# A change to a kernel

A Trainium2 kernel in raw Bass. Each change is traced through the code before it is run; then its result is given, and at the end why.

## The inputs

From the reference program:

~~~python
kernel_name = 'mk_pixart_seq_d4_seqx_r4_d05e4d'
~~~

The reference program's inputs, by name, type and shape:

~~~text
x: float32 [2, 1024, 256]
ctx_1024: float32 [2, 64, 256]
cond_1024: float32 [2, 256]
L0_xcond_Wq: float32 [256, 256]
L0_xcond_bq: float32 [256]
L0_xcond_Wkv: float32 [256, 512]
L0_xcond_bkv: float32 [512]
L0_xcond_Wp: float32 [256, 256]
L0_xcond_bp: float32 [256]
L0_xcond_Wss_q: float32 [256, 512]
L0_xcond_bss_q: float32 [512]
L0_xcond_Wss_kv: float32 [256, 512]
L0_xcond_bss_kv: float32 [512]
L1_xcond_ln_gamma: float32 [256]
L1_xcond_ln_beta: float32 [256]
L1_xcond_Wq: float32 [256, 256]
L1_xcond_Wk: float32 [256, 256]
L1_xcond_Wv: float32 [256, 256]
L1_xcond_router_W: float32 [768, 3]
L1_xcond_router_b: float32 [3]
L1_xcond_e_w1: float32 [3, 768, 512]
L1_xcond_e_b1: float32 [3, 512]
L1_xcond_e_w2: float32 [3, 512, 256]
L1_xcond_e_b2: float32 [3, 256]
L1_xcond_gate_w1: float32 [768, 256]
L1_xcond_gate_b1: float32 [256]
L1_xcond_gate_w2: float32 [256, 256]
L1_xcond_gate_b2: float32 [256]
L1_xcond_out_w: float32 [256, 256]
L1_xcond_out_b: float32 [256]
L2_xcond_W_mod: float32 [256, 1536]
L2_xcond_b_mod: float32 [1536]
L2_xcond_W_qkv: float32 [256, 768]
L2_xcond_b_qkv: float32 [768]
L2_xcond_W_proj: float32 [256, 256]
L2_xcond_b_proj: float32 [256]
L2_xcond_W_qc: float32 [256, 256]
L2_xcond_b_qc: float32 [256]
L2_xcond_W_kvc: float32 [256, 512]
L2_xcond_b_kvc: float32 [512]
L2_xcond_W_cproj: float32 [256, 256]
L2_xcond_b_cproj: float32 [256]
L2_xcond_W_mlp1: float32 [256, 1024]
L2_xcond_b_mlp1: float32 [1024]
L2_xcond_W_mlp2: float32 [1024, 256]
L2_xcond_b_mlp2: float32 [256]
L3_xcond_w_ada: float32 [256, 2304]
L3_xcond_b_ada: float32 [2304]
L3_xcond_w_qkv: float32 [256, 768]
L3_xcond_b_qkv: float32 [768]
L3_xcond_w_so: float32 [256, 256]
L3_xcond_b_so: float32 [256]
L3_xcond_w_q: float32 [256, 256]
L3_xcond_b_q: float32 [256]
L3_xcond_w_kv: float32 [256, 512]
L3_xcond_b_kv: float32 [512]
L3_xcond_w_co: float32 [256, 256]
L3_xcond_b_co: float32 [256]
L3_xcond_w_m1: float32 [256, 2048]
L3_xcond_b_m1: float32 [2048]
L3_xcond_w_m2: float32 [1024, 256]
L3_xcond_b_m2: float32 [256]
~~~

## The kernel

This version passes the check below. Parts that the changes do not touch are left out, as marked.

~~~python
from contextlib import ExitStack
import numpy as np
import concourse.bass as bass
import concourse.mybir as mybir
F32 = mybir.dt.float32
F32R = mybir.dt.float32r
ALU = mybir.AluOpType
ACT = mybir.ActivationFunctionType
X = mybir.AxisListType.X
P = 128
D = 256
KC = D // P
B = 2
L = 1024
T = L // P
NB = 2
TB = T // NB
BLK = TB * P
H = 16
HD = D // H
HC = P // HD
S = 64
SHIFT = 64
E = 3
RH = 512
MC = E * RH // P
HID = 1024
NC_HID = HID // P
TOPK = 16
VS = HD + 1
# ... lines 31 to 46 left out
C_COND, C_B2 = 118, 122
N_COL = 128
# ... lines 49 to 55 stand in the diff
N_FIRST = N_SPR + 2 * 16
N_FILL = N_SPR // 2 + 2 * 16
N_MROW = 2 * 16
UNITS = H * T
LEAD = 14
N_RA = 9 * 16
N_UNIT = T * KC
N_CU = NB * KC
# ... lines 64 to 66 left out
N_ROW = 8
R_G_A, R_G_SA, R_G_CA, R_BP0, R_B_A, R_BCP, R_B_SA, R_B_CA = range(N_ROW)
# ... lines 69 to 71 left out
TAIL_KEY = 2 * TAIL + turns_before(UNITS)
def key_entries(p, half):
    return 2 * max(0, 2 * T * p + T * half + 10 - LEAD) + 2 * p + half + 1
def key_bank(n):
    k = n - TAIL_KEY
    spare = [4 + (TAIL_KEY + i + 2) % 3 for i in range(3)] + [1, 3]
# ... lines 78 to 83 left out
def bursts_at_end(n):
    first = (NP - 1) * T
    return {2 * first + 2: (first - 1,), 2 * first + 4: (), 2 * first + 6: (first, first + 1)}.get(n, (n // 2 - 2,))
def build(nc, out, g):
    es = ExitStack()
    with es:
# ... lines 90 to 93 left out
        def keep(name, shape, dt=F32):
            size = int(np.prod(shape[1:])) * 4
            o = top[0]
            top[0] = o + (size + 31) // 32 * 32
            return at(name, shape, dt, o)
# ... lines 99 to 104 left out
        ident = keep("ident", [P, P])
        head_mask = keep("head_mask", [P, HC])
        ones_ctx = keep("ones_ctx", [P, 32])
        ones_win = keep("ones_win", [P, 2, 32])
        ones_pair = keep("ones_pair", [P, 2 * HD])
        parity = keep("parity", [P, 2])
        minus_max = keep("minus_max", [P, KC, P])
        mxw = keep("mxw", [P, T, P])
        bk3 = keep("bk3", [P, 2, KC])
        minus_half = keep("minus_half", [P, TB])
        sel_r = keep("sel_r", [P, E, P], F32R)
        vb2 = keep("vb2", [P, D])
        vb3 = keep("vb3", [P, D])
        rb = keep("rb", [P, E])
        colT = keep("colT", [P, N_COL])
        mod2 = keep("mod2", [P, B, N_MC])
        kT2 = keep("kT2", [P, 3, KC, B, S])
        v_ctx2 = keep("v_ctx2", [P, B, 3, HC, 32])
        kw2 = keep("kw2", [P, B, KC, S + E])
# ... lines 124 to 130 left out
        hT = keep("hT", [P, NB, KC, BLK])
# ... lines 132 to 140 left out
        mxT = keep("mxT", [2 * T, 2, P], F32R)
        filler = keep("filler", [P, BLK], F32R)
        row_of = keep("row_of", [P, B * N_ROW], F32R)
        row_hl = keep("row_hl", [P, D], F32R)
        fr = keep("fr", [P, 2, TB, 4])
# ... lines 146 to 150 left out
        RF = region(48 * 1024)
        assert top[0] <= nc.sbuf_usable_end, (top[0], nc.sbuf_usable_end)
        K1 = 1024
        def weights(start, items):
# ... lines 155 to 164 left out
        (wproj, wqc, wcp, wm1, wm2, wqkv3, wso, wq3, wco), e1 = weights(RC1, [
            ("wproj", [P, KC, D]), ("wqc", [P, KC, D]), ("wcp", [P, KC, D]), ("wm1", [P, KC, HID]),
            ("wm2", [P, NC_HID, D]), ("wqkv3", [P, KC, 3 * D]), ("wso", [P, KC, D]), ("wq3", [P, KC, D]),
            ("wco", [P, KC, D])])
# ... lines 169 to 186 left out
        xhat = at("xhat", [P, T, D], F32, RF)
# ... lines 188 to 190 left out
        oT = at("oT", [P, NB, KC, BLK], F32, RF + 8 * K1)
# ... lines 192 to 226 left out
        v2 = at("v2", [P, T, H * VS + HD], F32, RC2 + 12 * K1)
        pt = at("pt", [P, 8, L], F32, RF + 16 * K1)
        full = [hT[:, :, qk, :] for qk in range(2)]
        accS = at("accS", [P, 2, BLK], F32, RF + 8 * K1)
# ... lines 231 to 247 left out
        ps = es.enter_context(nc.psum_tensor("ps", [P, 8, 512], F32))
# ... lines 249 to 256 left out
        ln_turned, hT_ready = sem("ln_turned"), sem("hT_ready")
        q_done, qT_ready = sem("q_done"), sem("qT_ready")
        kblk_ready, kpair_ready, cm_ready, cm_read, cm_turned, maxT_ready, cs_ready, cs_exp, csum_done, cpv_done, co_ready = (sem(n) for n in (
            "kblk_ready", "kpair_ready", "cm_ready", "cm_read", "cm_turned", "maxT_ready", "cs_ready", "cs_exp", "csum_done", "cpv_done", "co_ready"))
        ts_ready, ts_read, top_marked, top_sub, top_exp, top_ready, tp_turned, tpT_ready, tpv_done, to_ready, to_turned, toT_ready = (sem(n) for n in (
# ... lines 262 to 271 left out
        ot_turned, passed = sem("ot_turned"), sem("passed")
# ... lines 273 to 281 left out
        ring_ready, ring_read, hi_ready, lo_ready, full_done, full_ready = (sem(n) for n in (
            "ring_ready", "ring_read", "hi_ready", "lo_ready", "full_done", "full_ready"))
        st_ready, st_read, pv2_done, acc_read, mt_ready = (sem(n) for n in (
# ... lines 285 to 290 left out
        wt_ready, wt_read, wm_turned, maxW_ready, ws_ready, wp_exp, wpv_done, wo_ready = (sem(n) for n in (
# ... lines 292 to 396 left out
        def _(pe):
# ... lines 398 to 502 left out
            for c in range(KC):
                ins = pe.transpose(ps[0:64, 0, c * P:(c + 1) * P], s_cols[:, c, :], ident[:, :])
            ins.then_inc(set_pe, 1)
            pe.wait_ge(set_dve, 8)
            for b in range(B):
                v_ctx, kw = v_ctx2[:, b, :, :, :], kw2[:, b, :, :]
# ... lines 509 to 520 stand in the diff
                    linear(bank, w, 0, hT[:, k], (hT_ready, b * 2 * N_HT + 2 * (ln_i + k))).then_inc(q_done, 1)
                    linear(bank + 1, w, 1, hT[:, k]).then_inc(q_done, 1)
                def residual(i, k, bank=None, whole=False):
                    bank = 4 * k if bank is None else bank
                    for c in range(KC):
                        if not whole or c == 0:
                            pe.wait_ge(yT_ready, b * 12 + 2 * (2 * YT_ORDER[i] + k) + (KC if whole else c + 1))
                        for t in range(TB):
                            turned = yT7[:, c, :] if (i, k) == (7, 1) else yT[:, k, c, :]
                            ins = pe.transpose(ps[:, bank + t // 2, t % 2 * D + c * P:t % 2 * D + (c + 1) * P],
# ... lines 531 to 547 stand in the diff
                def context_attention(i, norm, col, wq, step, w):
                    t0, h0, u0 = b * T + T // 2 * i, b * 2 * NB + NB * i, b * 2 * N_CU + N_CU * i
                    def token_scores(j):
                        if j % 2:
                            pe.wait_ge(cm_read, t0 + j)
# ... lines 553 to 559 left out
                    def turn_maxima(k):
                        pe.wait_ge(cm_read, t0 + 2 * (k + 1))
# ... lines 562 to 579 left out
                    def sums(u):
                        bank = (4, 6, 4, 0)[u]
                        pe.wait_ge(cs_exp, 2 * (u0 + u) + 2)
                        if u == 0:
                            pe.wait_ge(cm_read, t0 + T // 2)
                        if u == 2:
                            pe.wait_ge(co_ready, u0 + 1)
# ... lines 587 to 593 left out
                        ins.then_inc(cpv_done, 1)
                    led = i == 0 and b > 0
# ... lines 596 to 612 stand in the diff
                        linear(6, wq, 0, hT[:, 1], (hT_ready, b * 2 * N_HT + 2 * (col + 1))).then_inc(q_done, 1)
                        pe.wait_ge(x_final, b * NB)
# ... lines 615 to 620 stand in the diff
                    if led:
                        token_scores(1)
# ... lines 623 to 635 left out
                    sums(2)
                    values(2)
# ... lines 638 to 645 stand in the diff
                pe.wait_ge(ra_ld, b * N_RA + N_RA)
                n0, j0 = b * 2 * MC, b * 2 * E
                def evidence_scores(k):
                    pe.wait_ge(hT_ready, b * 2 * N_HT + 2 * (2 + k + 1))
# ... lines 650 to 670 left out
                def logits(k, tiles=range(TB)):
# ... lines 672 to 674 left out
                    for t in tiles:
                        rows, cols = slice(t * P, (t + 1) * P), slice(MC * P + D, MC * P + D + E)
# ... lines 677 to 714 left out
                def hidden_tokens(n):
# ... lines 716 to 720 left out
                    cols = slice(m % 4 * P, (m % 4 + 1) * P)
# ... lines 722 to 822 left out
                uses, keys = [0], [0]
# ... lines 824 to 841 left out
                def query_scores(p, u):
                    bank = take()
                    if p == 0:
                        for e in range(2):
                            r, t, half = slice(64 * e, 64 * e + 3 * HD), u // T * TB + u % TB, u % T // TB
# ... lines 847 to 855 left out
                def turn_maxima(p, half):
                    bank = take_key()
                    pe.wait_ge(mt_ready, b * 2 * NP + 2 * p + half + 1)
                    pe.transpose(ps[0:2 * T, bank, 0:P], mhl[:, p % 2, half, :, :, :].rearrange("p e i t -> p (e i t)").bitcast(F32), ident[:, :]).then_inc(st_ready, 1)
                def key_scores(p, u, i):
                    half, e, kc = u // T, u % 2, 2 * (u % T // 2) + i
                    r = slice(64 * e, 64 * e + KA)
                    bank = take_key()
                    entry_of[2 * T * p + u] = keys[0]
                    pe.matmul(ps[:, bank, :], kx[r, p % 4, kc * P:(kc + 1) * P], qx[r, p % 4, half * 512:(half + 1) * 512],
                              start=True, stop=True).then_inc(st_ready, 1)
                def weigh_values(w, i):
                    p, half, kc = w // T, w % T // TB, 2 * (w % TB) + i
                    pe.wait_ge(st_read, b * N_KEY + entry_of[2 * w + 1])
# ... lines 870 to 890 stand in the diff
                values(1, (0,))
                pe.wait_ge(v2_clear, b + 1)
                first = N_SPR // 2
                loads = {1: 3 * b * N_SPR + N_SPR, 2: 2 * b * N_SPR + N_SPR, 3: b * (first + 2 * N_SPR) + first + N_SPR, 4: 3 * b * N_SPR + 2 * N_SPR,
                         5: 2 * b * N_SPR + 2 * N_SPR, 6: b * (first + 2 * N_SPR) + first + 2 * N_SPR, 7: 3 * b * N_SPR + 3 * N_SPR}
                for n in range(-LEAD, TAIL):
                    (p, u), m = divmod(n, 2 * T), n + LEAD
                    q, at_m = divmod(m, 2 * T)
                    if n >= 0:
                        if n == 0:
                            pe.wait_ge(gates_ready, b + 1)
                        elif n == 1:
                            pe.wait_ge(full_ready, b * 4 + 4)
                        elif n == 6 * T:
                            pe.wait_ge(fill_ld, b * N_FILL + N_FILL)
                        if u % T == 0:
                            pe.wait_ge(mrow_ld[u // T], (b * NP + p + 1) * N_MROW)
# ... lines 908 to 923 left out
                    elif m == 6:
                        pe.wait_ge(full_ready, b * 4 + 1)
# ... lines 926 to 931 left out
                    elif m == 9:
                        pe.wait_ge(st_read, b * N_KEY + 1)
# ... lines 934 to 936 left out
                    elif m == 11:
                        full_step(7, left)
                        pe.wait_ge(v_ready, b * 3 + 2)
                        for j in range(3):
                            o = N_ROW * b + R_G_A + j
                            ins = pe.matmul(ps[:, 4 + j // 2, j % 2 * D:(j % 2 + 1) * D], row_of[:, o:o + 1].broadcast_to([P, P]), row_hl[:, :], start=True, stop=True)
# ... lines 943 to 953 stand in the diff
                    if at_m == 9 and 1 <= q < NP:
                        turn_maxima(q, 0)
                    elif at_m == 1 and 1 <= q <= NP:
                        turn_maxima(q - 1, 1)
                    if u == 13 and p >= 1:
                        finish(p - 1)
                for n in range(TAIL, UNITS, 2):
                    p, u = divmod(n, 2 * T)
                    if u % T == 0:
                        pe.wait_ge(mrow_ld[u // T], (b * NP + p + 1) * N_MROW)
# ... lines 964 to 966 left out
                    for w in bursts_at_end(n):
                        for i in range(2):
# ... lines 969 to 992 stand in the diff
                def hidden_features(k, m, terms=TERMS):
                    for wp, sp in terms:
# ... lines 995 to 1031 left out
                u0 = b * N_UNIT
# ... lines 1033 to 1097 left out
                t0 = b * T
# ... lines 1099 to 1133 left out
                for u in range(N_UNIT):
                    window_scores(u)
# ... lines 1136 to 1142 stand in the diff
                        window_tokens(u + 9, 1)
                    if u == 7:
# ... lines 1145 to 1147 left out
                    elif u == 12:
                        query(2, 0, 14, wq3, bank=0)
# ... lines 1150 to 1152 left out
                def top_turn(t):
                    pe.wait_ge(top_ready, t0 + t + 1)
                    if t:
                        pe.wait_ge(toT_ready, t0 + t)
                    for half in range(2):
                        if half and t:
                            pe.wait_ge(to_ready, t0 + t)
# ... lines 1160 to 1173 left out
                def up(n):
                    k, m = n // NC_HID, n % NC_HID
                    def halves(terms, inc, each=False, first=True):
                        for i in range(2):
                            if n and first:
                                pe.wait_ge(h3_read, 2 * (n0 + n) - 1 + i)
                            for wp, part in terms:
                                src = hTlo[:, k] if part else hs3[k]
# ... lines 1182 to 1196 left out
                def down(n):
# ... lines 1198 to 1203 left out
                    for j in range(KC):
                        cols = slice(j * P, (j + 1) * P)
                        for i, (w, part) in enumerate(((hi[:, cols], prod_hi), (w3b_lo[:, m, cols], prod_hi), (hi[:, cols], prod_lo))):
                            ins = pe.matmul(ps[:, 6 * (1 - k) + j, :], w, part[k][:, m % 4, :],
                                            start=m == 0 and i == 0, stop=m == NC_HID - 1 and i == 2)
# ... lines 1209 to 1215 stand in the diff
                    if t:
                        top_scores(t + 2)
                        keep_busy(5, 4)
                        top_turn_outputs(t - 1)
                        keep_busy(5, 10)
                    top_turn(t)
                    top_values(t)
                    if t == 0:
                        keep_busy(6, 5)
                        ln(6, 1)
                        keep_busy(6, 4)
# ... lines 1227 to 1233 stand in the diff
                top_scores(7)
                top_turn_outputs(4)
                keep_busy(5, 8)
                ln(7, 0, 6)
                keep_busy(5, 8)
# ... lines 1239 to 1252 left out
                top_turn(7)
                down(3)
# ... lines 1255 to 1261 stand in the diff
                ln(7, 1, 2)
                up(7)
# ... lines 1264 to 1289 left out
        def _(act):
            def affine(dst, src, scale, bias):
                return act.activation(dst, src, ACT.Identity, bias=bias, scale=scale)
# ... lines 1293 to 1311 left out
            for bb in range(B):
                for c in range(KC):
                    col = C_COND + bb * KC + c
# ... lines 1315 to 1323 left out
            for e in range(E + 1):
                act.wait_ge(set_pe, 10 + e)
                for bb in range(B):
                    r = slice(S * bb, S * bb + S)
                    if e == 0:
                        act.activation(vw2[r, bb, MC * P + D:MC * P + D + E], ps[r, 7, D:D + E], ACT.Copy)
                        ins = act.activation(vw2[r, bb, MC * P:MC * P + D], ps[r, 7, 0:D], ACT.Copy)
                    else:
                        ins = act.activation(vw2[r, bb, (e - 1) * RH:e * RH], ps[r, 3 + e, :], ACT.Copy)
                ins.then_inc(set_act, 1)
# ... lines 1334 to 1347 stand in the diff
                        for c in range(KC):
                            evict(high(c), c).then_inc(hs2_hi if i == 4 else hs3_hi, 1)
                    for c in range(KC):
                        evict(hT[:, k, c, :], c).then_inc(hT_ready, 1)
                    if i == 1:
                        for c in range(KC):
                            ins = evict(high(c), c)
                        ins.then_inc(hs1_hi, 1)
                def query(i, k, col, bank=None, b=b):
                    bank = 4 * k + 2 if bank is None else bank
                    for c in range(KC):
                        act.wait_ge(q_done, b * 4 * N_Q + 2 * (2 * i + k) + c + 1)
                        ins = affine(qT[:, k, c, :], ps[:, bank + c, :], 1.0, colT[:, col + c:col + c + 1])
                    ins.then_inc(qT_ready, 1)
                def residual(k, bank, scale, bias, dst=yT):
                    for c in range(KC):
                        affine(dst[:, c, :] if dst is yT7 else dst[:, k, c, :], ps[:, bank + c, :], mod[:, scale + c:scale + c + 1],
                               bias[:, c:c + 1]).then_inc(yT_ready, 1)
                def context_attention(i, norm, norm_cols, col, next_ln, cols):
                    h0, u0 = b * 2 * NB + NB * i, b * 2 * N_CU + N_CU * i
                    def maxima(k):
                        act.wait_ge(cm_turned, h0 + k + 1)
                        act.activation(maxT[:, k, :], ps[:, 6 * k, :], ACT.Copy).then_inc(maxT_ready, 1)
                    def exp(u):
                        act.wait_ge(cs_ready, u0 + u + 1)
                        if u >= 2:
                            act.wait_ge(cpv_done, u0 + u - 1)
                        for r in range(0, 4, 2):
                            act.activation(ctxT[:, u % 2, r:r + 2, :], ps[:, r:r + 2, :], ACT.Exp, scale=QK_SCALE).then_inc(cs_exp, 1)
# ... lines 1377 to 1384 stand in the diff
                    exp(0)
                    exp(1)
# ... lines 1387 to 1392 stand in the diff
                    act.wait_ge(p1_sub, b * NB + k + 1)
                    act.activation(p1[:, k, :, 0, :], p1[:, k, :, 0, :], ACT.Exp, scale=L1_SCALE).then_inc(p1_exp, 1)
                def evidence_turned(k):
                    act.wait_ge(p1_turned, b * NB + k + 1)
                    act.activation(p1T[:, k, :], ps[:, 2 + 3 * k, :], ACT.Copy).then_inc(p1T_hi, 1)
                def logits_exp(k):
                    act.wait_ge(lg_sub, b * NB + k + 1)
                    act.activation(lg[:, :, 0:E], lg[:, :, 0:E], ACT.Exp).then_inc(lg_exp, 1)
# ... lines 1401 to 1439 left out
                u0 = b * N_RING
                keys, turned = [0], {}
                def high_part(qk, k, bank):
                    col = (C_BQ2, C_BK2)[qk]
                    affine(dense[2 * qk][:, k * BLK:(k + 1) * BLK], ps[:, bank, :], 1.0, colT[:, col:col + 1]).then_inc(hi_ready, 1)
# ... lines 1445 to 1448 left out
                def next_key():
                    n = keys[0]
                    keys[0] += 1
                    act.wait_ge(st_ready, b * N_KEY + n + 1)
                    return key_bank(n)
                def maximum_rows(half):
                    act.activation(mxT[:, half, :], ps[0:2 * T, next_key(), 0:P], ACT.Copy).then_inc(st_read, 1)
                def probabilities(n, i):
                    bank = next_key()
# ... lines 1458 to 1468 stand in the diff
                act.wait_ge(ring_ready, u0 + 1)
                high_part(1, 1, 1)
                act.wait_ge(ring_ready, u0 + 2)
# ... lines 1472 to 1476 left out
                act.wait_ge(v2_clear, b + 1)
                for j in range(2):
# ... lines 1479 to 1484 stand in the diff
                act.activation(gates[:, 2, :], ps[:, 5, 0:D], ACT.Copy).then_inc(gates_ready, 1)
                act.wait_ge(full_done, b * 6 + 6)
# ... lines 1487 to 1489 left out
                for n in range(-LEAD, UNITS):
                    (p, u), m = divmod(n, 2 * T), n + LEAD
                    q, at_m = divmod(m, 2 * T)
                    if m < UNITS:
                        scored += 1
                    if 0 <= n < TAIL:
                        probabilities(n, 0)
# ... lines 1497 to 1504 stand in the diff
                        maximum_rows(1)
                    if u == 3 and p >= 1:
                        outputs(p - 1)
# ... lines 1508 to 1518 stand in the diff
                    act.wait_ge(done, n0 + k * NC_HID + NC_HID)
                    residual(k, 4 + 2 * k, scale, bias)
# ... lines 1521 to 1546 left out
                u0 = b * N_UNIT
                def window_maxima(k):
                    act.wait_ge(wm_turned, b * NB + k + 1)
                    act.activation(maxW[:, k, :], ps[:, 2 - 2 * k, :], ACT.Copy).then_inc(maxW_ready, 1)
                def window_exp(u):
                    act.wait_ge(ws_ready, u0 + u + 1)
                    if u >= 2:
                        act.wait_ge(wpv_done, u0 + u - 1)
                    act.activation(wprobT[:, u % 2, :, :].rearrange("p (r o) q -> p r (o q)", o=2), ps[:, 4:8, 0:2 * P], ACT.Exp, scale=QK_SCALE).then_inc(wp_exp, 1)
                t0 = b * T
                def top_copy(t):
                    act.wait_ge(ts_ready, t0 + t + 1)
                    if t >= 3:
# ... lines 1560 to 1565 stand in the diff
                    if u == 7:
                        window_maxima(1)
                    elif u == 11:
                        ln(6, 0, (mod, M3_SC_CA, M3_SH_CA), 0)
                    elif u == 12:
                        query(2, 0, C_BQ3C, 0)
                    elif u == 13:
                        top_copy(0)
                def exp(t):
                    act.wait_ge(top_sub, t0 + t + 1)
                    act.activation(prob3[:, (t + 2) % 3, :], prob3[:, (t + 2) % 3, :], ACT.Exp, scale=QK_SCALE).then_inc(top_exp, 1)
                def turned(t):
                    for half in range(2):
                        act.wait_ge(tp_turned, 2 * t0 + 2 * t + half + 1)
                        if t >= 2:
                            act.wait_ge(tpv_done, t0 + t - 1)
                        act.activation(probT[:, t % 2, 4 * half:4 * half + 4, :], ps[:, 2 + half, :].rearrange("p (j q) -> p j q", q=P), ACT.Copy).then_inc(tpT_ready, 1)
                def outputs3(t):
                    act.wait_ge(to_turned, t0 + t + 1)
                    act.activation(oT[:, t // TB, :, t % TB * P:(t % TB + 1) * P], ps[:, 2, 0:D].rearrange("p (c q) -> p c q", c=KC), ACT.Copy).then_inc(toT_ready, 1)
                def hidden(n):
# ... lines 1587 to 1592 left out
                    col = C_BM13 + NC_HID + m
# ... lines 1594 to 1665 left out
        def _(dve):
            steps = [0]
            def link(ins):
                steps[0] += 1
                ins.then_inc(dve_step, 1)
                dve.wait_ge(dve_step, steps[0])
# ... lines 1672 to 1718 left out
            def statistics(b, i, k):
                o = TB * ((2 * b + k) % 3)
                for t in range(TB):
                    ins = dve.bn_stats(st[:, k, t, :], x[:, o + t, :])
                link(ins)
                for t in range(TB):
                    ins = dve.bn_aggr(mv[:, k, t, :], st[:, k, t, :])
                link(ins)
                dve.tensor_scalar(ve[:, k, :], mv[:, k, :, 1], EPS5 if i < 2 else EPS6, None, ALU.add).then_inc(ve_ready, 1)
            def normalise(b, i, k):
                o = TB * ((2 * b + k) % 3)
                dve.wait_ge(rstd_ready, b * 2 * N_LN + 2 * i + k + 1)
                for t in range(TB):
                    dve.tensor_scalar(xhat[:, TB * k + t, :], x[:, o + t, :], mv[:, k, t, 0:1], rstd[:, k, t:t + 1], ALU.subtract, ALU.mult).then_inc(xhat_ready, 1)
# ... lines 1733 to 1790 left out
            statistics(0, 0, 1)
# ... lines 1792 to 1794 left out
            link(dve.tensor_copy(row_hl[0:64, :], ps[0:64, 0, 0:D]))
            dve.tensor_tensor(row_hl[32:64, :], ps[32:64, 0, 0:D], row_hl[32:64, :].bitcast(F32), ALU.subtract).then_inc(set_dve, 1)
            dve.wait_ge(set_dve, 14)
# ... lines 1798 to 1818 stand in the diff
                                                head_mask[:, :].unsqueeze(2).broadcast_to([P, HC, S]), ALU.mult)
                    dve.tensor_copy(vx[:, :, 0:2 * HD], v_ctx[:, i, :, :])
                    dve.tensor_copy(vx[:, :, 2 * HD:], ones_ctx[:, :].unsqueeze(1).broadcast_to([P, HC, 64 - 2 * HD])).then_inc(kblk_ready, 1)
                def outputs(t, bank, u0, done, turned, ready):
                    dve.wait_ge(done, u0 + t + 1)
                    o = ps[:, bank, :].rearrange("p (j c) -> p j c", j=HC)
                    r = rs[:, t % 2 * H:(t % 2 + 1) * H].rearrange("p (j a) -> p j a", a=2)
                    link(dve.reciprocal(r, o[:, :, 2 * HD:2 * HD + 2]))
                    if t >= 2:
                        dve.wait_ge(turned, u0 + t - 1)
                    dve.tensor_tensor(o_tok[:, t % 2, :].rearrange("p (j a d) -> p j a d", j=HC, a=2), o[:, :, 0:2 * HD].rearrange("p j (a d) -> p j a d", a=2),
                                      r.unsqueeze(3).broadcast_to([P, HC, 2, HD]), ALU.mult).then_inc(ready, 1)
                def context_attention(i, step):
                    t0, u0 = b * T + T // 2 * i, b * 2 * N_CU + N_CU * i
                    def maximum(j):
                        dve.wait_ge(cm_ready, t0 + j + 1)
# ... lines 1835 to 1893 left out
                n0, j0 = b * NB * MC, b * 2 * E
# ... lines 1895 to 1900 left out
                def add_expert(j):
# ... lines 1902 to 1906 left out
                    for c in range(KC):
                        col = C_B2 + KC * e + c
# ... lines 1909 to 1980 left out
                def low_part(qk, k, bank):
                    dve.wait_ge(hi_ready, b * 6 + (1, 2, 4, 3)[2 * k + qk])
                    col, r = (C_BQ2, C_BK2)[qk], slice(k * BLK, (k + 1) * BLK)
# ... lines 1984 to 1989 left out
                u0 = b * N_RING
                uses = [0]
                def place():
                    n = uses[0]
                    uses[0] += 1
                    dve.wait_ge(ring_ready, u0 + n + 1)
                    return ps[:, 2 * (n % 2):2 * (n % 2) + 2, :]
                def query_maximum(p, u):
                    if p == 0:
                        dst = mmq[:, u % T // TB, :, u % TB]
                        return dve.tensor_reduce(dst, place(), X, ALU.max).then_inc(ring_read, 1)
                    e, t = 1 - u % 2, u // 2
                    return dve.tensor_reduce(mm[:, p % 2, e, t:t + 1], place().rearrange("p a q -> p (a q)"), X, ALU.max).then_inc(ring_read, 1)
                def maxima(p, half):
                    dve.wait_ge(ring_read, u0 + uses[0])
                    top = mm[:, p % 2, :, half * TB:(half + 1) * TB]
                    if p == 0:
# ... lines 2007 to 2019 stand in the diff
                low_part(1, 1, 1).then_inc(ring_read, 1)
                place()
                low_part(0, 1, 3).then_inc(ring_read, 1)
                for n in range(-LEAD, UNITS):
                    (p, u), m = divmod(n, 2 * T), n + LEAD
                    q, at_m = divmod(m, 2 * T)
                    if m < UNITS:
                        query_maximum(q, at_m)
                        if at_m % T == T - 1:
# ... lines 2029 to 2038 stand in the diff
                    for c in range(KC):
                        dve.wait_ge(hT_ready, b * 2 * N_HT + 2 * (10 + k) + c + 1)
                        dve.tensor_tensor(hs[:, k, 1, c, :], hT[:, k, c, :], hs[:, k, 0, c, :].bitcast(F32), ALU.subtract).then_inc(hs_lo, 1)
# ... lines 2042 to 2103 left out
                t0 = b * T
# ... lines 2105 to 2145 left out
                def add(k, bank):
# ... lines 2147 to 2203 left out
        def _(pool):
# ... lines 2205 to 2213 left out
            for b in range(B):
                def ln(i, blocks=range(NB)):
                    for k in blocks:
                        pool.wait_ge(ve_ready, b * 2 * N_LN + 2 * i + k + 1)
                        pool.tensor_tensor(rstd[:, k, :], ve[:, k, :], minus_half[:, :], ALU.pow).then_inc(rstd_ready, 1)
# ... lines 2219 to 2237 left out
                def part(qk, part, p, cols, done):
# ... lines 2239 to 2359 left out
                t0 = b * T
# ... lines 2361 to 2394 left out
def constants():
    row = np.arange(P)
# ... lines 2397 to 2403 left out
    for part in range(2):
# ... lines 2405 to 2428 left out
~~~

## The check

Each version is built for the chip and then run in the instruction-level simulator with its race detector on. The run must end, and the outputs must be finite and agree with the reference within bounds. A version can fail by a data race, a semaphore race, a deadlock, NaN or inf, wrong values, a read of memory that it has not written, or a refusal by the build. The simulator fills memory that was never written with NaN and refuses most reads of bytes that still belong to an earlier tile.

## Change 1, to the kernel above

~~~diff
--- before.py
+++ after.py
@@ -49,7 +49,8 @@
 N_LN, N_Q, N_RES = 8, 3, 8
 N_HT = 2 * N_LN + 2
 NP = H // 2
-N_RING = 2 + H * T + NP
+N_RING = 2 + H * T + NP + 1
+N_ACC = NP + 1
 N_KEY = 4 * T * NP + 2 * NP
 KA = 3 * HD + 2
 N_SPR = 12 * 16
@@ -509,12 +510,12 @@
                 def keep_busy(bank, times):
                     for _ in range(times):
                         pe.matmul(ps[:, bank, :], filler[:, 0:P], filler[:, :], start=True, stop=True)
-                def ln(i, k, bank=None, b=b):
+                def ln(i, k, bank=None, b=b, step=1):
                     bank = 4 * k if bank is None else bank
                     for t in range(TB):
                         pe.wait_ge(xhat_ready, b * 2 * N_LN * TB + (2 * i + k) * TB + t + 1)
                         for c in range(KC):
-                            ins = pe.transpose(ps[:, bank + c, t * P:(t + 1) * P], xhat[:, TB * k + t, c * P:(c + 1) * P], ident[:, :])
+                            ins = pe.transpose(ps[:, bank + step * c, t * P:(t + 1) * P], xhat[:, TB * k + t, c * P:(c + 1) * P], ident[:, :])
                     ins.then_inc(ln_turned, 1)
                 def query(i, k, ln_i, w, bank=None, b=b):
                     bank = 4 * k + 2 if bank is None else bank
@@ -531,17 +532,18 @@
                                                turned[:, t * P:(t + 1) * P], ident[:, :])
                             if c == KC - 1 and t % 2:
                                 ins.then_inc(y_turned, 1)
-                def projection(row, k, w, src, bank, sources):
+                def projection(row, k, w, src, banks, sources, steps=range(KC)):
                     column = row_of[:, N_ROW * b + row:N_ROW * b + row + 1].broadcast_to([P, P])
-                    for j in range(TB // 2):
-                        if j == 0 and sources[0] is not None:
-                            pe.wait_ge(*sources[0])
-                        pe.matmul(ps[:, bank + j, :], column, row_hl[:, :].unsqueeze(1).broadcast_to([P, 2, D]), start=True, stop=False)
-                    for c in range(KC):
+                    if steps[0] == 0:
+                        for j in range(TB // 2):
+                            if j == 0 and sources[0] is not None:
+                                pe.wait_ge(*sources[0])
+                            pe.matmul(ps[:, banks[j], :], column, row_hl[:, :].unsqueeze(1).broadcast_to([P, 2, D]), start=True, stop=False)
+                    for c in steps:
                         if sources[c + 1] is not None:
                             pe.wait_ge(*sources[c + 1])
                         for t in range(TB):
-                            ins = pe.matmul(ps[:, bank + t // 2, t % 2 * D:(t % 2 + 1) * D], src[:, k, c, t * P:(t + 1) * P], w[:, c, :],
+                            ins = pe.matmul(ps[:, banks[t // 2], t % 2 * D:(t % 2 + 1) * D], src[:, k, c, t * P:(t + 1) * P], w[:, c, :],
                                             start=False, stop=c == KC - 1 and t % 2 == 1)
                             if c == KC - 1 and t % 2:
                                 ins.then_inc(y_turned, 1)
@@ -596,17 +598,16 @@
                     if not led:
                         if i == 0:
                             pe.wait_ge(set_dve, 14)
-                        if i == 1:
-                            keep_busy(4, 5)
-                        ln(norm, 0)
-                        if i == 1:
-                            keep_busy(4, 2)
                         if i == 0:
+                            ln(norm, 0)
                             pe.wait_ge(wq_ld, 2 * 16)
-                        query(i, 0, col, wq)
-                        if i == 0:
+                            query(i, 0, col, wq)
                             pe.wait_ge(set_act, 7)
-                        ln(norm, 1)
+                            ln(norm, 1)
+                        else:
+                            ln(norm, 0, 0, b, 2)
+                            keep_busy(6, 2)
+                            query(i, 0, col, wq, 6)
                     pe.wait_ge(qT_ready, b * 2 * N_Q + 2 * i + 1)
                     pe.wait_ge(kpair_ready, b * 2 + i + 1)
                     if led:
@@ -615,6 +616,8 @@
                         token_scores(0)
                     else:
                         token_scores(0)
+                        if i == 1:
+                            ln(norm, 1)
                         linear(6, wq, 0, hT[:, 1], (hT_ready, b * 2 * N_HT + 2 * (col + 1))).then_inc(q_done, 1)
                         token_scores(1)
                     linear(7, wq, 1, hT[:, 1]).then_inc(q_done, 1)
@@ -638,8 +641,8 @@
                     sums(3)
                     values(3)
                     row = (R_BP0, R_BCP)[i]
-                    projection(row, 0, w, oT, 2, (None, (co_ready, u0 + 2), None))
-                    projection(row, 1, w, oT, 4 + 2 * i, ((co_ready, u0 + 3 - i), (co_ready, u0 + 3), (co_ready, u0 + 4)))
+                    projection(row, 0, w, oT, (2, 3), (None, (co_ready, u0 + 2), None))
+                    projection(row, 1, w, oT, (4 + 2 * i, 5 + 2 * i), ((co_ready, u0 + 3 - i), (co_ready, u0 + 3), (co_ready, u0 + 4)))
                     keep_busy(6 * (1 - i), 5)
                     ln(step + 1, 0, bank=2 * i)
                 context_attention(0, 0, 0, wq0, 0, wp0)
@@ -870,21 +873,31 @@
                     if w == 2 and i == 0:
                         pe.wait_ge(v_ready, b * 3 + 3)
                     if kc == 0 and half == 0 and p >= 1:
-                        pe.wait_ge(acc_read, b * NP + p)
+                        pe.wait_ge(acc_read, b * N_ACC + p)
+                    bank, first, last = 7, kc == 0 and half == 0, kc == T - 1 and half == 1
+                    if p == NP - 1:
+                        bank, first, last = 7 * (1 - half), kc == 0, kc == T - 1
+                        if first and half == 1:
+                            pe.wait_ge(ring_read, b * N_RING + N_RING - 2)
                     for e in range(2):
                         weights = pt[:, (2 * w + e) % 8, i * BLK:(i + 1) * BLK].rearrange("p (j a c) -> p j a c", a=2, c=P)
                         for part in range(2):
                             o = 32 * (2 * e + part)
-                            ins = pe.matmul(ps[o:o + 32, 7, half * 2 * P:(half + 1) * 2 * P], v2[:, kc, VS * (2 * p + e):VS * (2 * p + e) + 32],
-                                            weights[:, :, part, :], start=kc == 0 and half == 0, stop=kc == T - 1 and half == 1)
+                            ins = pe.matmul(ps[o:o + 32, bank, half * 2 * P:(half + 1) * 2 * P], v2[:, kc, VS * (2 * p + e):VS * (2 * p + e) + 32],
+                                            weights[:, :, part, :], start=first, stop=last)
                     if i == 1:
                         ins.then_inc(pv2_done, 1)
-                def finish(p):
+                def finish(p, half=0, steps=range(TB)):
                     bank = take()
-                    pe.wait_ge(acc_read, b * NP + p + 1)
-                    for j in range(TB):
+                    pe.wait_ge(acc_read, b * N_ACC + p + half + 1)
+                    for j in steps:
                         ins = pe.transpose(ps[:, bank, j * P:(j + 1) * P], accS[:, p % 2, j * P:(j + 1) * P], ident[:, :])
                     ins.then_inc(ring_ready, 1)
+                def turn_outputs(k, banks):
+                    for c in range(KC):
+                        for t in range(TB):
+                            ins = pe.transpose(ps[:, banks[c], t * P:(t + 1) * P], xhat[:, TB * k + t, c * P:(c + 1) * P], ident[:, :])
+                        ins.then_inc(ot_turned, 1)
                 linear(take() + 1, wqk2, KC, hT[:, 1], (hT_ready, b * 2 * N_HT + 10)).then_inc(ring_ready, 1)
                 linear(take() + 1, wqk2, 0, hT[:, 1]).then_inc(ring_ready, 1)
                 full_step(3)
@@ -943,11 +956,11 @@
                         ins.then_inc(gates_spread, 1)
                     elif m == 12:
                         full_step(7, right)
-                    elif m == 13:
-                        pe.wait_ge(full_ready, b * 4 + 3)
                     if n >= 0:
                         key_scores(p, u, 1)
-                    if 13 <= m and n < 4:
+                    if n == 0:
+                        pe.wait_ge(full_ready, b * 4 + 3)
+                    if 0 <= n < 4:
                         keep_busy(7, 2)
                     for i in bursts_of(n):
                         weigh_values(i // 2, i % 2)
@@ -969,24 +982,27 @@
                             weigh_values(w, i)
                     if n == TAIL:
                         turn_maxima(NP - 1, 1)
-                    if u == 12:
+                    if u == 6:
                         finish(p - 1)
-                for w in (UNITS // 2 - 2, UNITS // 2 - 1):
-                    for i in range(2):
-                        weigh_values(w, i)
-                finish(NP - 1)
-                assert uses == [N_RING] and keys == [N_KEY]
-                for k in range(NB):
-                    pe.wait_ge(ring_read, b * N_RING + N_RING)
-                    for c in range(KC):
-                        for t in range(TB):
-                            ins = pe.transpose(ps[:, 4 * k + c, t * P:(t + 1) * P], xhat[:, TB * k + t, c * P:(c + 1) * P], ident[:, :])
-                        ins.then_inc(ot_turned, 1)
+                    elif u == 12:
+                        finish(NP - 1, 0, range(0, 2))
+                    elif u == 14:
+                        pe.wait_ge(ring_read, b * N_RING + N_RING - 1)
+                        turn_outputs(0, (2, 7))
+                for i in range(2):
+                    weigh_values(UNITS // 2 - 2, i)
                 pe.wait_ge(rc1_ld, b * 9 * 16 + 9 * 16)
                 pe.wait_ge(gates_in, b * 3 + 3)
                 h0 = b * 2 * N_HT + 12
-                projection(R_B_A, 0, wproj, hT, 2, (None, (hT_ready, h0 + 1), (hT_ready, h0 + 2)))
-                projection(R_B_A, 1, wproj, hT, 6, (None, (hT_ready, h0 + 3), (hT_ready, h0 + 4)))
+                projection(R_B_A, 0, wproj, hT, (2, 7), ((hT_ready, h0 + 2), None, None), (0,))
+                for i in range(2):
+                    weigh_values(UNITS // 2 - 1, i)
+                projection(R_B_A, 0, wproj, hT, (2, 7), (None, None, None), (1,))
+                finish(NP - 1, 1, range(2, TB))
+                pe.wait_ge(ring_read, b * N_RING + N_RING)
+                turn_outputs(1, (1, 3))
+                projection(R_B_A, 1, wproj, hT, (4, 5), (None, (hT_ready, h0 + 3), (hT_ready, h0 + 4)))
+                assert uses == [N_RING] and keys == [N_KEY]
                 context_attention(1, 3, 8, wqc, 3, wcp)
                 TERMS = ((0, 0), (1, 0), (0, 1))
                 n0 = b * 2 * NC_HID
@@ -1136,7 +1152,7 @@
                     if u + 9 < N_UNIT:
                         window_tokens(u + 9, 0)
                     if u == 9:
-                        projection(R_B_SA, 0, wso, oT, 0, (None, (wo_ready, u0 + N_UNIT // 2), None))
+                        projection(R_B_SA, 0, wso, oT, (0, 1), (None, (wo_ready, u0 + N_UNIT // 2), None))
                     if u:
                         window_values(u - 1)
                     if u + 9 < N_UNIT:
@@ -1209,7 +1225,7 @@
                     ins.then_inc(w32_done, 1)
                 top_scores(1)
                 keep_busy(6, 10)
-                projection(R_B_SA, 1, wso, oT, 4, (None, (wo_ready, u0 + N_UNIT), None))
+                projection(R_B_SA, 1, wso, oT, (4, 5), (None, (wo_ready, u0 + N_UNIT), None))
                 top_scores(2)
                 keep_busy(6, 8)
                 for t in range(TB):
@@ -1227,7 +1243,7 @@
                         query(2, 1, 14, wq3)
                 keep_busy(5, 4)
                 top_turn_outputs(3)
-                projection(R_B_CA, 0, wco, oT, 4, (None, (toT_ready, t0 + TB), None))
+                projection(R_B_CA, 0, wco, oT, (4, 5), (None, (toT_ready, t0 + TB), None))
                 top_scores(6)
                 top_turn(4)
                 top_values(4)
@@ -1255,7 +1271,7 @@
                 top_values(7)
                 down(4)
                 top_turn_outputs(7)
-                projection(R_B_CA, 1, wco, oT, 0, ((ts_read, t0 + T), (toT_ready, t0 + T), None))
+                projection(R_B_CA, 1, wco, oT, (0, 1), ((ts_read, t0 + T), (toT_ready, t0 + T), None))
                 up(5)
                 up(6)
                 down(5)
@@ -1334,14 +1350,14 @@
             act.wait_ge(set_dve, 12)
             for b in range(B):
                 mod = mod2[:, b, :]
-                def ln(i, k, cols, bank=None, b=b):
+                def ln(i, k, cols, bank=None, b=b, step=1):
                     bank = 4 * k if bank is None else bank
                     act.wait_ge(ln_turned, b * 2 * N_LN + 2 * i + k + 1)
                     def evict(dst, c):
                         if cols is None:
-                            return act.activation(dst, ps[:, bank + c, :], ACT.Copy)
+                            return act.activation(dst, ps[:, bank + step * c, :], ACT.Copy)
                         table, scale, bias = cols
-                        return affine(dst, ps[:, bank + c, :], table[:, scale + c:scale + c + 1], table[:, bias + c:bias + c + 1])
+                        return affine(dst, ps[:, bank + step * c, :], table[:, scale + c:scale + c + 1], table[:, bias + c:bias + c + 1])
                     def high(c):
                         return hs1[:, k, c, :] if i == 1 else hs[:, k, 0, c, :] if i == 4 else hs3[k][:, c, :]
                     if i in (4, 7):
@@ -1377,8 +1393,8 @@
                     if i == 0 and b > 0:
                         query(i, 1, col, 6)
                     else:
-                        ln(norm, 0, norm_cols)
-                        query(i, 0, col)
+                        ln(norm, 0, norm_cols, 0, b, 1 + i)
+                        query(i, 0, col, 2 + 4 * i)
                         ln(norm, 1, norm_cols)
                         query(i, 1, col)
                     maxima(0)
@@ -1387,6 +1403,8 @@
                     maxima(1)
                     exp(2)
                     exp(3)
+                    if i == 1:
+                        act.activation(mxT[0:1, 0, 0:1], ident[0:1, 0:1], ACT.Gelu_apprx_tanh)
                     ln(next_ln, 0, cols, 2 * i)
                 context_attention(0, 0, (mod, M_SC_Q, M_SH_Q), C_BQ0, 1, (colT, C_GAMMA, C_BETA))
                 def evidence_exp(k):
@@ -1458,11 +1476,16 @@
                     if n % 2 == 0 and i == 0 and n >= 8:
                         act.wait_ge(pv2_done, b * T * NP + n // 2 - 3)
                     act.activation(pt[:, n % 8, i * 512:(i + 1) * 512], ps[:, bank, :], ACT.Exp, scale=QK_SCALE).then_inc(st_read, 1)
-                def outputs(p):
-                    act.wait_ge(pv2_done, b * T * NP + T * p + T)
+                def outputs(p, half=None):
+                    act.wait_ge(pv2_done, b * T * NP + T * p + (TB if half == 0 else T))
                     if p >= 2:
                         act.wait_ge(ring_ready, u0 + turned[p - 2])
-                    act.activation(accS[:, p % 2, :], ps[:, 7, :], ACT.Copy).then_inc(acc_read, 1)
+                    bank, cols = (7, slice(0, BLK)) if half is None else (7 * (1 - half), slice(half * 2 * P, (half + 1) * 2 * P))
+                    act.activation(accS[:, p % 2, cols], ps[:, bank, cols], ACT.Copy).then_inc(acc_read, 1)
+                def turned_outputs(k, banks):
+                    for c in range(KC):
+                        act.wait_ge(ot_turned, b * NB * KC + k * KC + c + 1)
+                        act.activation(hT[:, k, c, :], ps[:, banks[c], :], ACT.Copy).then_inc(hT_ready, 1)
                 def full_part(qk, k, bank):
                     col = (C_BQ2, C_BK2)[qk] + 1
                     affine(full[qk][:, k, :], ps[:, bank, :], 1.0, colT[:, col:col + 1]).then_inc(full_ready, 1)
@@ -1479,6 +1502,7 @@
                     ins = act.activation(v2[:, TB + 2 * j:TB + 2 * j + 2, 0:H * VS].rearrange("p t (h d) -> p t h d", d=VS)[:, :, :, 0:HD],
                                          ps[:, 4 + j, :].rearrange("p (t h d) -> p t h d", t=2, d=HD), ACT.Copy)
                 ins.then_inc(v_ready, 1)
+                act.activation(mxT[0:1, 0, 0:1], ident[0:1, 0:1], ACT.Exp)
                 maximum_rows(0)
                 act.wait_ge(gates_spread, b + 1)
                 act.activation(gates[:, 0:2, :], ps[:, 4, :].rearrange("p (j n) -> p j n", j=2), ACT.Copy)
@@ -1497,8 +1521,12 @@
                         probabilities(n, 1)
                     elif n >= TAIL and n % 2:
                         for i in range(2):
+                            if n == UNITS - 1 and i == 1:
+                                turned_outputs(0, (2, 7))
                             for unit in (n - 1, n):
                                 probabilities(unit, i)
+                        if n == UNITS - 5:
+                            outputs(NP - 1, 0)
                     if at_m == 9 and 1 <= q < NP:
                         maximum_rows(0)
                     elif at_m == 1 and 1 <= q <= NP:
@@ -1508,11 +1536,8 @@
                     if u == 13 and p >= 1:
                         scored += 1
                         turned[p - 1] = scored
-                outputs(NP - 1)
-                for k in range(NB):
-                    for c in range(KC):
-                        act.wait_ge(ot_turned, b * NB * KC + k * KC + c + 1)
-                        act.activation(hT[:, k, c, :], ps[:, 4 * k + c, :], ACT.Copy).then_inc(hT_ready, 1)
+                outputs(NP - 1, 1)
+                turned_outputs(1, (1, 3))
                 context_attention(1, 3, None, C_BQC, 4, (mod, M_SC_M, M_SH_M))
                 n0 = b * NB * NC_HID
                 def mlp_out(done, k, scale, bias):
@@ -1560,6 +1585,7 @@
                         act.wait_ge(tp_turned, 2 * t0 + 2 * t - 4)
                     act.activation(prob3[:, (t + 2) % 3, :], ps[:, 0:2, :].rearrange("p a n -> p (a n)"), ACT.Copy).then_inc(ts_read, 1)
                 window_queries_keys(1)
+                act.activation(mxT[0:1, 0, 0:1], ident[0:1, 0:1], ACT.Exp)
                 window_maxima(0)
                 for u in range(N_UNIT):
                     window_exp(u)
@@ -1798,21 +1824,14 @@
             normalise(0, 0, 1)
             for b in range(B):
                 v_ctx, kT, rc = v_ctx2[:, b, :, :, :], kT2[:, :, :, b, :], rc2[:, b, :]
-                def residual(i, k, bank=None):
+                def residual(i, k, bank=None, step=1):
                     bank = 4 * k if bank is None else bank
                     for j in range(TB // 2):
                         dve.wait_ge(y_turned, b * 4 * N_RES + 2 * (2 * i + k) + j + 1)
                         o = TB * ((2 * b + k) % 3) + 2 * j
                         two = x[:, o:o + 2, :].rearrange("p t d -> p (t d)")
-                        ins = dve.tensor_tensor(two, two, ps[:, bank + j, :], ALU.add)
+                        ins = dve.tensor_tensor(two, two, ps[:, bank + step * j, :], ALU.add)
                     return ins
-                def residual_norm(i):
-                    link(residual(i, 0, 2))
-                    statistics(b, i + 1, 0)
-                    link(residual(i, 1, 6))
-                    normalise(b, i + 1, 0)
-                    statistics(b, i + 1, 1)
-                    normalise(b, i + 1, 1)
                 def build_keys(i):
                     for c in range(KC):
                         dve.tensor_tensor(kblk[:, c, :, :], kT[:, i, c, :].unsqueeze(1).broadcast_to([P, HC, S]),
@@ -2007,13 +2026,14 @@
                         link(dve.tensor_tensor(top, mmq[:, 0, :, :], mmq[:, 1, :, :], ALU.max))
                     link(dve.tensor_copy(mhl[:, p % 2, half, :, 0, :], top))
                     dve.tensor_tensor(mhl[:, p % 2, half, :, 1, :], top, mhl[:, p % 2, half, :, 0, :].bitcast(F32), ALU.subtract).then_inc(mt_ready, 1)
-                def finish(p):
-                    acc = place()[:, 0, :].rearrange("p (j e h c) -> p j e h c", j=TB, e=2, h=2)
-                    link(dve.reciprocal(fr[:, p % 2, :, :].rearrange("p j (e h) -> p j e h", h=2), acc[:, :, :, :, HD]))
+                def finish(p, j0=0, j1=TB):
+                    acc = place()[:, 0, :].rearrange("p (j e h c) -> p j e h c", j=TB, e=2, h=2)[:, j0:j1]
+                    share = fr[:, p % 2, j0:j1, :].rearrange("p j (e h) -> p j e h", h=2)
+                    link(dve.reciprocal(share, acc[:, :, :, :, HD]))
                     for half in range(2):
-                        ins = dve.tensor_tensor(xhat[:, half::2, 2 * HD * p:2 * HD * (p + 1)].rearrange("p t (e d) -> p t e d", d=HD),
+                        ins = dve.tensor_tensor(xhat[:, 2 * j0 + half:2 * j1:2, 2 * HD * p:2 * HD * (p + 1)].rearrange("p t (e d) -> p t e d", d=HD),
                                                 acc[:, :, :, half, 0:HD],
-                                                fr[:, p % 2, :, :].rearrange("p j (e h) -> p j e h", h=2)[:, :, :, half].unsqueeze(3).broadcast_to([P, TB, 2, HD]), ALU.mult)
+                                                share[:, :, :, half].unsqueeze(3).broadcast_to([P, j1 - j0, 2, HD]), ALU.mult)
                     ins.then_inc(ring_read, 1)
                 low_part(1, 0, 2).then_inc(lo_ready, 1)
                 place()
@@ -2029,10 +2049,16 @@
                             maxima(q, at_m // T)
                     if u == 13 and p >= 1:
                         finish(p - 1)
-                finish(NP - 1)
+                finish(NP - 1, 0, TB // 2)
+                link(residual(2, 0, 2, 5))
+                finish(NP - 1, TB // 2, TB)
                 assert uses[0] == N_RING
+                statistics(b, 3, 0)
                 pair_keys(b, 1)
-                residual_norm(2)
+                normalise(b, 3, 0)
+                link(residual(2, 1, 4))
+                statistics(b, 3, 1)
+                normalise(b, 3, 1)
                 context_attention(1, 3)
                 n0 = b * NB * NC_HID
                 def tokens_lo(k):
~~~

### Trace

**1. Hunks.**
- Constants: `N_RING` 138→139; new `N_ACC` = 9.
- PE and ACT `ln`: `step` on the bank index.
- `projection`: bank tuple, `steps`; later callers get tuples with the old banks.
- PE `context_attention`, i=1: `ln(3,0)` into banks 0, 2; fillers bank 6; `query` banks 6, 7; `ln(3,1)` after `token_scores(0)`.
- `weigh_values`: `acc_read` base `N_ACC`; p=7 half 0 in bank 7, half 1 in bank 0.
- PE `finish` split; new `turn_outputs`.
- `full_ready` +3 wait moves from m=13 to n=0; `keep_busy(7, 2)` dropped at n=-1.
- PE tail: `finish(6)` at u=6, `finish(7)` halves, banks (2,7), (1,3), (4,5).
- ACT: context banks follow; three added writes to `mxT[0:1, 0, 0:1]`; `outputs` split; `turned_outputs`.
- DVE: `residual` step, `residual_norm` inlined, `finish` split.

**2. Constants.** NP=8, UNITS=128, TB=4, `N_KEY` = 256+16 = 272. `TAIL` is left out. The old tail fired `finish(p - 1)` at `u == 12`, once, so TAIL lies in p=7. ACT's `n == UNITS - 5` test sits in the tail branch, and `u == 6` needs TAIL ≤ 118.

**3. Counts.** Ring: 2 + 128 + finish(0..6) + two halves = 139 on PE and DVE; both asserts fit. `acc_read`: `outputs(0..6)` plus two halves = 9. `finish(7, 0)` waits 8, `finish(7, 1)` waits 9. `ot_turned` stays 4 per batch and `hT_ready` +4 from `h0`. `y_turned`: the `(0,)` call adds none, the `(1,)` call adds 2, k=1 adds 2, as DVE expects.

**4. Ring positions, batch 0.** The last query score is m=127, n=113. Entries ahead of `finish(6)`: 2+128+6 = 136. `finish(6)` is index 136, `finish(7,0)` 137, `finish(7,1)` 138. By `place()`, banks are 0, 2, 0.

**5. Bank 0 as accumulator.** Does half 1 of p=7 overwrite the `finish(6)` result? `pe.wait_ge(ring_read, b * N_RING + N_RING - 2)` waits 137, the DVE increment after it reads index 136. First use is w=60, at n=124 by `n // 2 - 2`, after u=6 (n=118). Closed. `finish(7,1)` transposes into bank 0 after `acc_read` 9, the ACT read of columns 256:512; DVE then reads j=2..3, those columns. ACT `outputs(7, 1)` waits `pv2_done` 64, after w=63.

**6. Bank 7.** Half 0 is w=56..59, closing at kc=7; `outputs(7, 0)` waits 56+4 = 60, met at n=122, and runs after n=123. `turn_outputs(0, (2, 7))` at n=126 follows `finish(7,0)` at n=124 (`acc_read` 8) and `ring_read` 138, the DVE read of bank 2. Both banks are free.

**7. Data for `turn_outputs(0)`.** It reads `xhat` tiles 0..3. DVE `finish(7, 0, 2)` writes `xhat[:, half:4:2]`, tiles 0..3, from `accS` columns 0:256, written by `outputs(7, 0)`. The second call writes tiles 4..7, read after `ring_read` 139. Shapes are [P,2,2,16] on all operands.

**8. Projection into (2,7).** The bias matmul waits `hT_ready` h0+2, ACT's copies out of banks 2 and 7. Between its two halves only bank 0 receives matmuls, so no `start` clears the open groups. ACT reaches `turned_outputs(0)` at n=127 between i=0 and i=1; it waits `ot_turned`, which PE raises at n=126 after waits on DVE and earlier ACT work. The key scores of n=126 are in left-out lines ahead of the bursts. No cycle shows. DVE `residual(2, 0, 2, 5)` reads banks 2 and 7, and precedes `finish(7, 2, 4)`, matching PE's order.

**9. Banks (1,3) and (4,5).** `key_bank`'s `spare` list holds 4..6, 1 and 3. `weigh_values(63, i)` waits `st_read` for unit 127; how `entry_of` is filled for tail units is left out. The old code wrote banks 1, 4, 5 at the same point, and `acc_read` 9 comes from an ACT instruction queued after every `probabilities`. `finish(7,1)` waits that value first, which closes it. Projection (4,5) bias follows the same wait.

**10. Context i=1.** `ln(3,0)` writes banks 0 and 2. Bank 0's reader, DVE `finish`, is covered by `ring_read` 139; bank 2's by `xhat_ready` from `normalise(b, 3, 0)`, after the linked residual. Query banks 6, 7: bank 7 likewise; bank 6's last reader is ACT before `acc_read` 9. `ln(3,1)` writes 4, 5 after `normalise(b, 3, 1)`, which follows `link(residual(2, 1, 4))`. The banks of `token_scores` are left out; bank 0 or 2 is freed by `qT_ready`, raised after ACT's `ln` copies. The k=1 `linear(6, …)` follows the `qT_ready` wait. `normalise(b, 3, 0)` overwrites `xhat` 0..3 after `y_turned`, which follows `turn_outputs(0)` on PE.

**11. Moved `full_ready` wait.** It now follows `key_scores(0,0,1)` and precedes the bank-7 fillers at n=0. At n=-1 bank 7 is no longer written. `full_step` is left out, so the first key scores' dependence on this value cannot be read; key operands are `kx`, `qx`, gated by `mrow_ld`.

**12. Added write before `maximum_rows(0)`.** ACT issues
`act.activation(mxT[0:1, 0, 0:1], ident[0:1, 0:1], ACT.Exp)`,
then `maximum_rows(0)`: wait `st_ready` 1, then a Copy to `mxT[:, 0, :]`, which contains element [0,0,0]. Two ACT writes hit the same four bytes. The first carries no `then_inc`; the wait between them is on `st_ready`, raised by PE's `turn_maxima`, which waits `mt_ready` from DVE and nothing from this instruction. No printed semaphore says the first write finished. The Trainium skill's page "PSUM — Partial Sum Buffer" states that the ScalarE queue is strict FIFO, and that a completion signal is an increment attached to the instruction. FIFO gives start order. Its page "VectorE: DVE Perf Modes" warns that a same-engine read-after-write is unsafe without a semaphore; for write-after-write the Trainium skill does not say. Both come from one in-order datapath and the later Copy replaces the value, so a wrong result needs the one-element write to land after a later instruction. The pair remains unordered by semaphores, a possible race and not a certain one.

**13. Readers of `mxT`.** They are in left-out lines. The step-12 write sits directly before a position that already overwrote `mxT[:, 0, :]`, behind the waits on `ring_ready` and `v2_clear`. The Gelu write and the window-phase write come after the attention phase. The last half-0 rows were loaded before PE passed `mrow_ld[0]` for p=7, and ACT has since waited on later PE increments (`cs_ready`, `ot_turned`), which orders them. The Gelu write and the window write are separated by waits on PE values that depend on intervening ACT increments. `ident` is FP32 in SBUF, `mxT` F32R, as in the existing Copy; operands are legal.

**14. Weighing.** Counts agree, every moved PSUM access closes on a printed wait, and no cycle or stale read appears. The open points are the same-engine double write of step 12 and the unseen lines behind steps 9 and 11. None is certain; a failure would most likely be a data race there. The riskiest new PSUM access is the bank-0 accumulation of p=7 half 1, closed by `pe.wait_ge(ring_read, b * N_RING + N_RING - 2)`. The forecast is a pass, with moderate confidence.

Verdict before the run: it passes the check (chance of passing: 57 in 100).

### Result

The version failed with a data race.

~~~text
RaceCondition: Single-core race (core 0)
WRITE(mxT_84) without proper synchronization with prior op WRITE(mxT_84) which is Activation instruction #146, but this WRITE is only synchronized with Activation instructions through #143.
Prior Instruction I-9850 : ACT Activation out=[dt.float32r@mxT_84_set:[[256, 1], [1, 1]]] in=[dt.float32@ident_49_set:[[128, 1], [1, 1]], 0, 1, 0] func=ActivationFunctionType.Exp 
Current Instruction I-9852 : ACT Activation wait:S[st_ready]>=1 out=[dt.float32r@mxT_84_set:[[256, 16], [1, 128]]] in=[dt.float32@ps_set+3072:[[4096, 16], [1, 128]], 0, 1, 0] func=ActivationFunctionType.Copy  update:S[st_read]++1
~~~

## Trying a fix

Step 12 found this pair: I-9850, #146, is the added one-element Exp write to `mxT`; I-9852 is the Copy of `maximum_rows(0)`, whose `st_ready>=1` covers ACT only through #143. The repair tried here puts the Exp before an ACT increment that this wait already implies; `high_part(1, 1, 1)` supplies one.

~~~diff
--- before.py
+++ after.py
@@ -1490,4 +1490,5 @@
                     col = (C_BQ2, C_BK2)[qk] + 1
                     affine(full[qk][:, k, :], ps[:, bank, :], 1.0, colT[:, col:col + 1]).then_inc(full_ready, 1)
+                act.activation(mxT[0:1, 0, 0:1], ident[0:1, 0:1], ACT.Exp)
                 act.wait_ge(ring_ready, u0 + 1)
                 high_part(1, 1, 1)
@@ -1503,5 +1504,4 @@
                                          ps[:, 4 + j, :].rearrange("p (t h d) -> p t h d", t=2, d=HD), ACT.Copy)
                 ins.then_inc(v_ready, 1)
-                act.activation(mxT[0:1, 0, 0:1], ident[0:1, 0:1], ACT.Exp)
                 maximum_rows(0)
                 act.wait_ge(gates_spread, b + 1)
~~~

The Exp now precedes `high_part(1, 1, 1)`. DVE's `low_part(1, 1, 1)` waits for that `hi_ready` before `maxima(0, 0)` raises `mt_ready`, which PE's `turn_maxima(0, 0)` awaits before `st_ready`. The Copy is therefore ordered after the Exp. No count or space changes. The Gelu and window writes lie phases away from other `mxT` accesses, so they likely hold. The main risk is a second fault in the moved banks that this race hid; a pass is more likely than not. Chance of passing: 72 in 100.

The patched version passed the check.

The run confirms the new order for the Exp (not run on a chip). The patch cures the fault: the Copy now has a semaphore chain behind it. The forecast's chain rests partly on left-out lines: the call of `turn_maxima(0, 0)`, and `high_part(1, 1, 1)` being the third `hi_ready` increment. It gives up only the late place of the Exp, after the `v2` copies. The Gelu and window writes to `mxT` stayed and passed.

## Why change 1 failed

The message gives the rule for this pair: two Activation writes of the same bytes need a semaphore chain or an explicit drain between them, and queue order does not count. `maximum_rows(0)` also stands in the passing kernel. There no printed ACT write to `mxT` stood just before it, and earlier writes likely lay inside what its wait covers.

Harm on a chip is unsettled: the Trainium skill's page "VectorE: DVE Perf Modes" reports same-engine read-after-write hazards.

The trace in hindsight. Step 12 found the pair and then discounted it: "Both come from one in-order datapath and the later Copy replaces the value", hence "a possible race and not a certain one". It weighed the chance of a wrong value, while the check fails on the missing ordering alone. The step had already recorded that the Exp carries no `then_inc`. The Copy is the next ACT activation in the printed lines, so no ACT increment lies between the two and no wait can cover the Exp at that place on any schedule; step 14's "None is certain" was false. `link`, which makes VectorE wait on its own increments, showed the kernel ordering same-engine dependences by semaphore.

Step 12 also attributed `st_ready` 1 to `turn_maxima`, which is likely right, but that call is left out. Step 13 cleared the other two `mxT` writes on unseen reader lines; the patched version keeps both where they were and passes, so that conclusion held. The counts and banks of steps 2 to 8 recount correctly.

To carry over. When a raw Bass change adds an instruction whose output lands in a live buffer, find the accesses to those bytes before and after it, on the same engine too. Of each pair of compute instructions in which at least one is on ScalarE, VectorE or GpSimd, a semaphore chain must run to the second access from the first, or from a later compute instruction or an explicit drain of its engine; on one engine an explicit drain between the two serves as well. Where nothing of this orders two such writes to the same bytes, the race detector objects, even if the value written is never used.
